# A change to a kernel

A Trainium2 kernel in raw Bass. Each change is traced through the code before it is run; then its result is given, and at the end why.

## The inputs

The reference program's inputs, by name, type and shape:

~~~text
L0_attn_x: float32 [16, 512, 128]
L0_attn_Wq: float32 [128, 128]
L0_attn_bq: float32 [128]
L0_attn_Wk: float32 [128, 128]
L0_attn_bk: float32 [128]
L0_attn_Wv: float32 [128, 128]
L0_attn_bv: float32 [128]
L0_attn_Wo: float32 [128, 128]
L0_attn_bo: float32 [128]
L0_ffn_gate_w: float32 [8, 128]
L0_ffn_w1: float32 [8, 512, 128]
L0_ffn_w2: float32 [8, 128, 512]
L0_ffn_w3: float32 [8, 512, 128]
~~~

## The kernel

This version passes the check below. Parts that the changes do not touch are left out, as marked.

~~~python
from contextlib import ExitStack
import numpy as np
import concourse.bass as bass
from concourse import mybir
P = 128
NB, L, D = 16, 512, 128
NH = 16
DK = D // NH
NT = NB * L
QC = L // P
HG = 4
NG = NH // HG
# ... lines 13 to 18 left out
E, F = 8, 512
# ... lines 20 to 31 left out
EPS = 1e-5
# ... lines 33 to 35 left out
def layer(nc, xT, x, wqT, wkT, wvT, woT, bq, bk, bv, bo, gateT, w1T, w3T, w2T, out):
    f32, bf16, i32 = mybir.dt.float32, mybir.dt.bfloat16, mybir.dt.int32
    ALU, ACT, AXX = mybir.AluOpType, mybir.ActivationFunctionType, mybir.AxisListType.X
# ... lines 39 to 46 left out
    with ctx:
        def sb(name, shape, dt=f32):
            return ctx.enter_context(nc.sbuf_tensor(name + "_sb", shape, dt))
        def sem(name):
            return ctx.enter_context(nc.semaphore(name))
# ... lines 52 to 74 left out
        qk_parts = [sb(f"{n}_parts", [P, PARTS, L], bf16) for n in "qk"]
        VE = [sb(f"values{n}", [P, QC, NH, VW]) for n in range(2)]
        notkey0 = sb("notkey0", [P, 1])
        warm = sb("warm", [P, 1])
        rowmax = [sb(f"rowmax{n}", [P, HG * QC]) for n in range(2)]
        negmax = [sb(f"negmax{n}", [HG * QC, P]) for n in range(2)]
        negmax_parts = [sb(f"negmax_parts{n}", [HG * QC, MR, P], bf16) for n in range(2)]
        TN = sb("TN", [P, NG, L // VW, VW])
        recips = sb("recips", [P, 3, NG * QC * HG])
        T1, T2 = (sb(n, [P, NG, L // VW, DK]) for n in ("T1", "T2"))
        attn = sb("attn", [P, L // VW, NG, DK])
        attnT = sb("attnT", [D, L])
# ... lines 87 to 93 stand in the diff
        eoff = sb("eoff", [P, E])
        top = sb("top", [P, 2, QC])
        mags = sb("magnitudes", [P, QC, E])
        rank = sb("rank", [P, QC])
        H = sb("H", [P, 2, QC, E])
        Hs = sb("Hs", [P, QC, E])
        place = sb("place", [P, QC, E])
        dist = sb("dist", [P, 2, QC, E])
        absl = sb("absl", [P, QC, E])
        factor = sb("factor", [P, 2, QC, E])
        kept = sb("kept", [P, 2, QC, E])
        expd = sb("expd", [P, 2, QC, E])
        wsum = sb("wsum", [P, 2, QC])
        prefix = sb("prefix", [P, 2, QC, E])
        offs = sb("offs", [P, QC + 1, E])
        pos = [sb(f"pos{n}", [P, 2, QC], i32) for n in range(2)]
        dest = sb("dest", [P, 2, QC])
        XE = [sb(f"sent{n}", [P, QC, 2, ROW]) for n in range(2)]
        padrow = sb("padrow", [P, ROW])
        partition = sb("partition", [P, 1])
        tile_no = sb("tile_no", [1, TILES])
        table_words = maxima_sb[1][0:1, :, :].rearrange("p n q -> p (n q)").bitcast(f32)
        table_at = [0]
        def table(words):
            first = table_at[0]
            table_at[0] += words
            return table_words[:, first:table_at[0]]
        expert, row0, woff, tile_step = (table(TILES) for n in range(4))
        cnt, tiles, cum, taken, move, upto, start = (table(E) for n in range(7))
# ... lines 123 to 177 left out
        s_cleared = sem("values_and_rows_cleared")
        s_parts_stored, STORES = [sem(f"{n}_parts_stored") for n in "qk"], (16, 16 * 3)
        s_qk_loaded, UNIT_LOADS = [sem(f"qk_loaded{n}") for n in range(2 * NG)], 16 * 2
        s_maxima_in, MAXIMA_LOADS = [sem(f"maxima_operands_loaded{n}") for n in range(MB)], 16 * 2 * 2
        s_v_step = sem("values_without_key0")
        s_mx_ready, s_mx_done = sem("mx_ready"), sem("mx_done")
        s_m_split, s_m_split_step = sem("m_split"), sem("m_split_step")
        s_m_loaded = [sem(f"m_loaded{n}") for n in range(2)]
        s_ring_ready, s_ring_done = sem("ring_ready"), sem("ring_done")
        s_pv_ready, s_acc_drained = sem("pv_ready"), sem("acc_drained")
        s_norm, s_at = sem("norm_step"), sem("attn_transposed")
# ... lines 189 to 194 stand in the diff
        s_w13, s_w2 = sem("expert_weights_in"), sem("expert_weights_out")
        s_xg = [sem(f"xg_loaded{n}") for n in range(RING)]
        s_xb_in = [sem(f"row_blocks_loaded{n}") for n in range(BRING)]
        s_turned = sem("rows_turned")
        s_up, s_lin, s_silu, s_h = sem("up_ready"), sem("lin_ready"), sem("silu_done"), sem("h_done")
        s_w_copied = sem("tile_weights_copied")
        s_y_ready, s_y = sem("y_ready"), sem("y_drained")
        s_y_out = [sem(f"y_scattered{n}") for n in range(YRING)]
        s_f_in = [sem(f"final_loaded{n}") for n in range(FRING)]
        s_f_step, s_f_rstd, s_f_sum = sem("final_step"), sem("final_rstd"), sem("final_sum")
        s_f_norm = sem("final_norm")
        s_f_stored = [sem(f"final_stored{n}") for n in range(RRING)]
        s_f_vareps = sem("final_vareps")
        UNITS, STEPS = NB * NG, 2 * QC
        PERIODS = range(-2, NB * NG)
        def is_unit(u):
            return 0 <= u < UNITS
        def is_seq(b):
            return 0 <= b < NB
        BEHIND = {(0, 3): ("k1", 2), (1, 3): ("v0", 1), (1, 5): ("v1", 1), (1, 7): ("px", -2),
                  (2, 5): ("wo0", -1), (2, 7): ("wo1", -1), (3, 3): ("q0", 3), (3, 5): ("q1", 3), (3, 7): ("k0", 3)}
# ... lines 216 to 223 stand in the diff
            ring_count += 1
        for p in PERIODS:
            for k in range(STEPS):
                if is_unit(p):
                    ring_at["st", p, 2 * k] = ring_count
                    ring_at["st", p, 2 * k + 1] = ring_count + 1
                    ring_count += 2
                if k == 1 and is_unit(p + 1):
                    ring_at["mT", p + 1] = ring_count
                    ring_count += 1
                if (p, k) in ONCE:
                    ring_at[ONCE[p, k]] = ring_count
                    ring_count += 1
                if p > -2 and (p % NG, k) in BEHIND:
                    name, off = BEHIND[p % NG, k]
                    if is_seq(p // NG + off):
# ... lines 240 to 261 left out
        def score_queries(b, g):
            return q_parts_d[b % 2, :, :, HG * g * L:HG * (g + 1) * L].rearrange("t d q -> (t d) q")\
                .unsqueeze(1).to_broadcast([PARTS * DK, PARTS, HG * L])
# ... lines 265 to 280 left out
            return (s_first_split, 8 - which) if b == 0 else (s_split, split_no(b, which) + 1)
        def halves(t):
            return HALVES if t < FULL else 1
        def rows_in(t):
            return s_xg[t % RING], 16 * (t // RING + 1)
        def blocks_in(t):
            return s_xb_in[t % BRING], 16 * (P // VW) * (t // BRING + 1)
        def blocks(t):
            return XB[t % BRING][:, 0:P * halves(t)]
        def rows_out(t):
            return s_y_out[t % YRING], 16 * sum(halves(n) for n in range(t % YRING, t + 1, YRING))
# ... lines 292 to 298 stand in the diff
            def load_xT(b):
                if is_seq(b - 2):
                    sp.wait_ge(s_ring_ready, ring_at["v1", b - 2] + 1)
                sp.dma_start(xT_sb[b % 2][:, :], xT[:, b * L:(b + 1) * L]).then_inc(s_xT[b % 2], 16)
            load_xT(0)
            sp.dma_start(wk_sb[:, :], wkT).then_inc(s_weights_qk, 16)
            load_xT(1)
            for dst, src in ((wvg_sb[:, 0:D], wvT), (gate_sb[:, :], gateT)):
                sp.dma_start(dst, src).then_inc(s_weights, 16)
            for j in range(HG):
                sp.dma_start(wo_sb[VW * j:VW * (j + 1), :],
                             woT.rearrange("(g j d) n -> j g d n", j=HG, d=DK)[j]).then_inc(s_weights, 16)
            sp.dma_start(bv_sb[:, :], bv.to_broadcast([P, D])).then_inc(s_weights, 16)
            sp.dma_start(bo_sb[:, :], bo.to_broadcast([P, D])).then_inc(s_weights, 16)
            def by_head(planes):
                return planes.rearrange("t d (h q) -> (d h) t q", q=L)
            def load_x(b):
                if is_seq(b - 1):
                    sp.wait_ge(s_ysum, b)
                sp.dma_start(x_sb[:, :, :], x_b[b]).then_inc(s_x, 16)
            def store_parts(b, which):
                sp.wait_ge(*split_done(b, which))
                if is_seq(b - 2):
# ... lines 322 to 387 left out
            for p in PERIODS[1:]:
# ... lines 389 to 391 left out
                if g == 1 and is_seq(b - 1):
                    load_x(b - 1)
                if g == 1 and is_seq(b + 2):
# ... lines 395 to 403 left out
                if UNITS - 2 * NG < p <= UNITS - NG:
                    load_weights(p - 1, s_w13, (W1, w1T), (W3, w3T))
                elif p > UNITS - NG:
# ... lines 407 to 414 left out
            sp.wait_ge(s_pv_ready, UNITS - NG)
            sp.wait_ge(s_mx_ready, QC * UNITS)
# ... lines 417 to 433 left out
            for t in range(TILES + 2):
                if t == 2:
                    load_weights(UNITS - 1, s_w2, (W2, w2T))
# ... lines 437 to 449 left out
            sp.wait_ge(s_pv_ready, UNITS)
# ... lines 451 to 468 left out
        def _(pe):
# ... lines 470 to 511 left out
            def behind(name, b):
# ... lines 513 to 531 left out
                                                start=True, stop=True)
                elif name in ("v0", "v1"):
                    for i in range(QC // 2):
                        c = QC // 2 * int(name[1:]) + i
                        last = nc.tensor.matmul(bank[:, (D + E) * i:(D + E) * (i + 1)], xT_sb[b % 2][:, P * c:P * (c + 1)],
                                                wvg_sb[:, :], start=True, stop=True)
                elif name in ("wo0", "wo1"):
                    pe.wait_ge(s_at, b + 1)
                    if b == 0:
                        pe.wait_ge(s_ring_done, ring_at["gw", 0] + 1)
                    for i in range(QC // 2):
                        c = QC // 2 * int(name[2:]) + i
# ... lines 544 to 550 stand in the diff
                last.then_inc(s_ring_ready, 1)
            pe.wait_ge(s_pool_const, 1)
            spare = ones[:, :].bitcast(bf16)
            for n in range(WARMING[0]):
                nc.tensor.matmul(acc_ps[:, 0, 0:2 * P], spare[:, 0:P], spare[:, :], start=True, stop=True)
            for what in BEFORE:
                behind(*what)
            for n in range(WARMING[1]):
                nc.tensor.matmul(acc_ps[:, 0, 0:2 * P], spare[:, 0:P], spare[:, :], start=True, stop=True)
            for p in PERIODS:
                b, g = divmod(p, NG)
                for k in range(STEPS):
# ... lines 563 to 582 left out
                    if p > -2 and (g, k) in BEHIND:
                        name, off = BEHIND[g, k]
                        if is_seq(b + off):
# ... lines 586 to 625 left out
            def beside(t, place):
                if t == 0:
                    for c in (0, 1) if place == 0 else (2, 3):
                        values(UNITS - 1, c)
                if (t, place) in TAIL_RING:
                    behind(*TAIL_RING[t, place])
            pe.wait_ge(s_mx_done, QC * UNITS)
# ... lines 633 to 653 left out
        def _(act):
# ... lines 655 to 673 left out
            def behind(name, b):
# ... lines 675 to 678 left out
                if name in ("q0", "q1", "k0", "k1"):
# ... lines 680 to 682 left out
                    done = nc.scalar.activation(full[which][:, half(name)], bank[:, 0:L // 2], ACT.Identity,
                                                bias=(bq_sb, bk_sb)[which][:, 0:1])
                elif name == "gc":
                    nc.scalar.activation(wvg_sb[:, D:D + E], bank[:, 0:E], ACT.Copy)
                    done = nc.scalar.activation(ysum[:, 0:2, :], bank[:, P:3 * P].rearrange("p (n d) -> p n d", n=2), ACT.Copy)
                elif name == "gw":
                    nc.scalar.activation(wog_sb[:, D:D + E], bank[:, 0:E], ACT.Copy)
                    done = nc.scalar.activation(bog_sb[:, :], bank[:, E:2 * E], ACT.Copy)
                elif name in ("v0", "v1"):
                    chunks = slice(QC // 2 * int(name[1:]), QC // 2 * (int(name[1:]) + 1))
# ... lines 693 to 699 left out
                    nc.scalar.activation(xgate[b % 3][:, chunks, :], rows[:, :, D:D + E], ACT.Copy)
                    done = nc.scalar.activation(VE[b % 2][:, chunks, :, DK:2 * DK],
                                                rows[:, :, 0:D].rearrange("p c (h d) -> p c h d", h=NH), ACT.Copy)
                elif name in ("wo0", "wo1"):
                    chunks = slice(QC // 2 * int(name[2:]), QC // 2 * (int(name[2:]) + 1))
# ... lines 705 to 707 left out
                    done = nc.scalar.activation(attn_out[:, chunks, :], bank[:, 0:QC // 2 * (D + E)]
                                                .rearrange("p (c d) -> p c d", c=QC // 2), ACT.Copy)
                elif name == "px":
                    done = nc.scalar.activation(prefix[:, :, :, :], bank[:, 0:2 * QC * E]
                                                .rearrange("p (s c e) -> p s c e", s=2, c=QC), ACT.Copy)
                done.then_inc(s_ring_done, 1)
            def magnitudes(b):
                act.wait_ge(s_logits, b + 1)
                if b > 0:
                    act.wait_ge(s_rt, RT * b)
                nc.scalar.activation(mags[:, :, :], LL[:, 0, :, :], ACT.Abs).then_inc(s_mags, 1)
            def routing_exp(b):
                act.wait_ge(s_rt, RT * b + 8)
# ... lines 721 to 727 stand in the diff
                if t >= 2:
                    act.wait_ge(s_lin, 2 * (t - 1))
                if t == FIRST:
                    act.wait_ge(s_tab_done, 3)
                expert = act.value_load(woff_i[0:1, t:t + 1], min_val=0, max_val=(E - 1) * F)
                for to, held in ((W1T, W1), (W3T, W3)):
                    nc.scalar.activation(to[t % 2], held[:, bass.ds(expert, F)], ACT.Copy, scale=2.0)\
                      .then_inc(s_w_copied, 1)
            for what in BEFORE:
                behind(*what)
            act.wait_ge(*first_stored(0))
            for r in range(2):
                nc.scalar.dma_start(maxima_rows(QM, 0, r), maxima_queries(0)).then_inc(maxima_in(0)[0], 16)
            for p in PERIODS:
                b, g = divmod(p, NG)
                for k in range(STEPS):
# ... lines 744 to 750 left out
                    if p > -2 and (g, k) in BEHIND:
                        name, off = BEHIND[g, k]
                        if is_seq(b + off):
                            behind(name, b + off)
                    if g == 0 and k % 2 == 1 and is_seq(b - 2):
                        normed_rows(b - 2, k // 2)
                    if (g, k) == (0, 2) and is_seq(b - 2):
                        magnitudes(b - 2)
                    if (g, k) == (0, 6) and is_seq(b - 2):
                        routing_exp(b - 2)
                    if (p, k) == (UNITS - 1, 5):
# ... lines 762 to 765 left out
            for t in range(TILES):
# ... lines 767 to 772 left out
                if t == 0:
                    act.wait_ge(s_pv_ready, UNITS - 1)
# ... lines 775 to 783 left out
                for place in range(2):
                    if (t, place) in TAIL_RING:
                        behind(*TAIL_RING[t, place])
# ... lines 787 to 796 left out
        def _(dve):
# ... lines 798 to 800 left out
            def lead(which):
# ... lines 802 to 805 left out
                V.tensor_tensor(exact[:, :], exact[:, :], parts[:, 0, :], ALU.subtract).then_inc(s_first_split, 1)
                dve.wait_ge(s_first_split, n + 2)
                V.tensor_copy(parts[:, 1, :], exact[:, :]).then_inc(s_first_split, 1)
            def rest(which):
                exact, parts = full[which], qk_parts[which]
                dve.wait_ge(s_first_split, 6 + (which == 0))
                V.tensor_tensor(parts[:, 2, :], exact[:, :], parts[:, 1, :], ALU.subtract).then_inc(s_first_split, 1)
# ... lines 813 to 817 left out
            def maxima(u, c):
# ... lines 819 to 822 left out
                V.tensor_reduce(rowmax[u % 2][:, :].rearrange("p (j c) -> p j c", c=QC)[:, :, c], mx_ps[:, :, :], axis=AXX,
                                op=ALU.max, negate=True).then_inc(s_mx_done, 1)
            def sums_by_query(u):
                b, g = divmod(u, NG)
                if g == 0 and b > 0:
                    dve.wait_ge(s_norm, NORM * (b - 1) + 7)
# ... lines 829 to 831 left out
            def second_sums(b):
                dve.wait_ge(s_acc_drained, NG * (b + 1))
                dve.wait_ge(s_norm, NORM * b)
                V.scalar_tensor_tensor(out=recips[:, 1, :], in0=SUMS[:, :, 2 * DK], scalar=1e-9, in1=SUMS[:, :, 2 * DK + 1],
                                       op0=ALU.mult, op1=ALU.max).then_inc(s_norm, 1)
            def reciprocals(b):
                dve.wait_ge(s_norm, NORM * b + 2)
                V.reciprocal(recips[:, 0, :], recips[:, 0, :]).then_inc(s_norm, 1)
            def attn_to_rows(b):
                dve.wait_ge(s_norm, NORM * (b + 1))
                if b > 0:
                    dve.wait_ge(s_ring_ready, ring_at["wo1", b - 1] + 1)
# ... lines 844 to 857 stand in the diff
                return x.unsqueeze(2).to_broadcast([P, QC, E])
            def per_choice(x):
                return x.unsqueeze(1).to_broadcast([P, 2, QC, E])
            def route(rb, step):
                par = rb % 2
                def rt(n):
                    dve.wait_ge(s_rt, RT * rb + n)
                if step in (0, 6):
                    if step == 0:
                        dve.wait_ge(s_logits, rb + 1)
                    rt(step)
                    s = step // 6
                    done = V.tensor_reduce(top[:, s, :], LL[:, s, :, :], axis=AXX, op=ALU.max)
                elif step in (1, 7):
                    rt(step)
                    s = step // 6
                    done = V.scalar_tensor_tensor(out=dist[:, s, :, :], in0=LL[:, s, :, :], scalar=-1.0,
                                                  in1=per_chunk(top[:, s, :]), op0=ALU.mult, op1=ALU.add)
                elif step in (2, 8):
                    rt(step)
                    done = V.scalar_tensor_tensor(out=absl[:, :, :], in0=dist[:, step // 6, :, :], scalar=0.0,
                                                  in1=rev[:, :, :], op0=ALU.is_equal, op1=ALU.mult)
                elif step in (3, 9):
                    rt(step)
                    done = V.tensor_reduce(rank[:, :], absl[:, :, :], axis=AXX, op=ALU.max)
                elif step in (4, 10):
                    rt(step)
                    done = V.tensor_tensor(H1 if step == 4 else H2, absl[:, :, :], per_chunk(rank[:, :]), ALU.is_equal)
                elif step == 5:
# ... lines 887 to 922 stand in the diff
            def tb(ins):
                step_of_tab[0] += 1
                ins.then_inc(s_tab, 1)
                dve.wait_ge(s_tab, step_of_tab[0])
            def whole_tiles(n, rows):
                tb(V.tensor_copy(tabi[:, :], n))
                tb(V.tensor_scalar(tabi[:, :], tabi[:, :], rows.bit_length() - 1, None, ALU.logical_shift_right))
                tb(V.tensor_copy(tiles, tabi[:, :]))
            def running_sum():
                of, into = padded[:, 0, :], padded[:, 1, :]
                tb(V.tensor_copy(of[:, E:2 * E], tiles))
                for shift in (1, 2):
                    tb(V.tensor_tensor(into[:, E:2 * E], of[:, E:2 * E], of[:, E - shift:2 * E - shift], ALU.add))
                    of, into = into, of
                tb(V.tensor_tensor(cum, of[:, E:2 * E], of[:, E - 4:2 * E - 4], ALU.add))
            def tile_places(first, last):
                ge, gn = tile_by_expert(first, last)
                which = slice(first, last)
                def by_tile(x):
                    return x.unsqueeze(1).to_broadcast([1, last - first, E])
                tb(V.tensor_scalar(move, tiles, -1.0, None, ALU.mult))
                tb(V.tensor_tensor(move, move, start, ALU.subtract))
                tb(V.tensor_tensor(move[:, 0:E - 1], move[:, 0:E - 1], start[:, 1:E], ALU.add))
                tb(V.tensor_tensor(ge, tile_no[:, 0:last - first].unsqueeze(2).to_broadcast([1, last - first, E]),
                                   by_tile(cum), ALU.is_ge))
                tb(V.tensor_reduce(expert[:, which], ge, axis=AXX, op=ALU.add))
            def tile_steps(first, last):
                ge, gn = tile_by_expert(first, last)
                no = tile_step[:, 0:last - first]
                tb(V.tensor_tensor(gn, ge, move.unsqueeze(1).to_broadcast([1, last - first, E]), ALU.mult))
                tb(V.tensor_reduce(no, gn, axis=AXX, op=ALU.add))
            def tile_rows(first, last, rows):
                which = slice(first, last)
                no = tile_step[:, 0:last - first]
                tb(V.tensor_tensor(no, tile_no[:, 0:last - first], no, ALU.add))
                tb(V.tensor_tensor(no, no, start[:, 0:1].to_broadcast([1, last - first]), ALU.add))
                tb(V.tensor_scalar(row0[:, which], expert[:, which], float(REGION), None, ALU.mult))
                tb(V.scalar_tensor_tensor(out=row0[:, which], in0=no, scalar=float(rows), in1=row0[:, which],
                                          op0=ALU.mult, op1=ALU.add))
                tb(V.tensor_copy(row0_i[:, which], row0[:, which]))
                tb(V.tensor_scalar(woff[:, which], expert[:, which], float(E - 1), float(F), ALU.min, ALU.mult))
                V.tensor_copy(woff_i[:, which], woff[:, which]).then_inc(s_tab_done, 1)
            def take(n):
                tb(V.tensor_scalar(upto, cum, float(n), None, ALU.min))
                tb(V.tensor_tensor(upto[:, 1:E], upto[:, 1:E], cum[:, 0:E - 1], ALU.subtract))
                tb(V.tensor_scalar(upto, upto, 0.0, None, ALU.max))
                tb(V.tensor_tensor(taken, taken, upto, ALU.add))
            def first_tables():
                dve.wait_ge(*stored(NB - 1, 0))
                dve.wait_ge(s_offs, OFFS * ROUTED + 1)
# ... lines 973 to 975 left out
                tb(V.tensor_tensor(cnt, offs[0:1, 0, :], eoff[0:1, :], ALU.subtract))
                whole_tiles(cnt, TK)
                running_sum()
                tile_places(0, FIRST)
            def full_by_expert():
                tb(V.tensor_tensor(cnt, offs[0:1, QC, :], eoff[0:1, :], ALU.subtract))
                whole_tiles(cnt, TK)
                tb(V.tensor_tensor(tiles, tiles, taken, ALU.subtract))
                tb(V.tensor_copy(start, taken))
                running_sum()
            def rest_by_expert():
                tb(V.tensor_scalar_add(cnt, cnt, float(P - 1)))
                whole_tiles(cnt, P)
# ... lines 989 to 995 stand in the diff
                    if k == 0 and is_unit(p - 2):
                        sums_by_query(p - 2)
                    if k % 2 == 0 and is_unit(p + 2):
                        maxima(p + 2, k // 2)
                    if is_seq(b - 1):
                        if (g, k) == (1, 0):
                            second_sums(b - 1)
                        elif (g, k) == (1, 2):
                            reciprocals(b - 1)
                        elif (g, k) == (2, 2):
# ... lines 1006 to 1014 stand in the diff
                    if is_seq(b - 2) and (g, k) in ROUTE and (p, k) not in LAST_ROUTES:
                        for step in ROUTE[g, k]:
                            route(b - 2, step)
                    if (g, k) == (3, 0) and is_seq(b - 1):
                        ln_stats(b - 1, range(0, 2))
                    if (p, k) == (UNITS - 2, 2):
                        first_tables()
                    if (p, k) == (UNITS - 1, 6):
                        for at in LAST_ROUTES:
                            for step in ROUTE[at[0] % NG, at[1]]:
                                route(NB - 3, step)
                        take(FIRST)
            def tail(t):
                if t == 0:
                    for step in range(0, 9):
                        route(NB - 2, step)
                    sums_by_query(UNITS - 2)
# ... lines 1032 to 1055 stand in the diff
                elif t == 22:
                    full_by_expert()
                elif t == 24:
                    tile_places(FIRST, FULL)
                    tile_steps(FIRST, FULL)
                elif t == 26:
                    tile_rows(FIRST, FULL, TK)
                elif t == 28:
                    take(FULL - FIRST)
                elif t == 30:
                    rest_by_expert()
                elif t == 32:
# ... lines 1068 to 1079 left out
            for t in range(TILES + 1):
# ... lines 1081 to 1086 left out
                if is_tile(t - 1):
# ... lines 1088 to 1091 left out
                    for w in range(halves(t - 1)):
                        at = TK * ((t - 1) % 2) + D * w
                        row = XG[(t - 1) % RING][:, w, :]
                        last = V.scalar_tensor_tensor(out=YO[(t - 1) % YRING][:, w, :], in0=y_ps[:, at:at + D],
                                                      scalar=row[:, D + 1:D + 2], in1=row[:, 0:D],
                                                      op0=ALU.mult, op1=ALU.add)
                    last.then_inc(s_y, 1)
                if is_tile(t):
                    dve.wait_ge(s_silu, t + 1)
                    n = P * halves(t)
                    for s in range(2):
                        part = slice(FC // 2 * s, FC // 2 * (s + 1))
                        dve.wait_ge(s_lin, 2 * t + s + 1)
                        V.tensor_tensor(HH[t % 2][:, part, 0:n], lin_ps[:, part, 0:n], SG[t % 2][:, part, 0:n], ALU.mult)\
                         .then_inc(s_h, 1)
            for b in range(NB):
# ... lines 1108 to 1115 left out
                for c in range(QC):
                    dve.wait_ge(s_f_step, 2 * QC * b + c + 1)
                    V.bn_aggr(f_meanvar[:, n, c, :], f_stats[:, n, c, :]).then_inc(s_f_step, 1)
                dve.wait_ge(s_f_step, 2 * QC * (b + 1))
                V.tensor_scalar(f_vareps[:, n, :], f_meanvar[:, n, :, 1], EPS, None, ALU.add)\
                 .then_inc(s_f_vareps, 1)
        @block.gpsimd
        def _(pool):
# ... lines 1124 to 1134 left out
            cst(G.tensor_scalar(centre[:, :], ident[:, :], -1.0 / D, 2.0, ALU.add, ALU.mult))
# ... lines 1136 to 1140 left out
            cst(G.tensor_scalar(eoff[:, :], eoff[:, :], 64.0, None, ALU.mult))
# ... lines 1142 to 1151 left out
            def split_negmax(u):
# ... lines 1153 to 1157 left out
                G.tensor_tensor(negmax_parts[u % 2][:, 1, :], negmax[u % 2][:, :], negmax_parts[u % 2][:, 0, :],
                                ALU.subtract).then_inc(s_m_split, 1)
            def split_lead(b, which):
# ... lines 1161 to 1168 left out
                G.tensor_tensor(exact[:, :], exact[:, :], parts[:, 0, :], ALU.subtract).then_inc(s_split_step, 1)
            def split_rest(b, which):
# ... lines 1171 to 1175 left out
                G.tensor_tensor(parts[:, 2, :], exact[:, :], parts[:, 1, :], ALU.subtract).then_inc(s_split, 1)
            def values_with_bias(b):
# ... lines 1178 to 1181 left out
                G.tensor_tensor(VEb[:, :, :, 0:DK], VEb[:, :, :, DK:2 * DK],
                                bv_sb[:, :].rearrange("p (h d) -> p h d", h=NH).unsqueeze(1)
                                           .to_broadcast([P, QC, NH, DK]), ALU.add).then_inc(s_v_step, 1)
            def values_without_key0(b):
                VEb = VE[b % 2]
                pool.wait_ge(s_v_step, 3 * b + 1)
                G.tensor_scalar(VEb[:, 0, :, DK:2 * DK], VEb[:, 0, :, 0:DK], notkey0[:, 0:1], None,
                                ALU.mult).then_inc(s_v_step, 1)
# ... lines 1190 to 1195 left out
            def per_head(n):
                return recips[:, n, :].unsqueeze(2).to_broadcast([P, NG * L // VW, DK])
            def product_of_sums(b):
                pool.wait_ge(s_norm, NORM * b + 1)
                G.tensor_tensor(product, second, z, ALU.mult).then_inc(s_norm, 1)
            def normalise_second(b):
                pool.wait_ge(s_norm, NORM * b + 3)
                G.tensor_tensor(inverse2, product, z, ALU.mult).then_inc(s_norm, 1)
                pool.wait_ge(s_norm, NORM * b + 4)
                G.tensor_tensor(product, product, second, ALU.mult).then_inc(s_norm, 1)
                G.tensor_tensor(by_head(T2), SUMS[:, :, DK:2 * DK], per_head(2), ALU.mult).then_inc(s_norm, 1)
            def normalise_first(b):
                pool.wait_ge(s_norm, NORM * b + 6)
                G.tensor_tensor(by_head(T1), SUMS[:, :, 0:DK], per_head(0), ALU.mult).then_inc(s_norm, 1)
            def normalised_sum(b):
                pool.wait_ge(s_norm, NORM * b + 7)
                if b > 0:
                    pool.wait_ge(s_at, b)
                G.tensor_tensor(attn[:, :, :, :].rearrange("p c g d -> p g c d"), T1[:, :, :, :], T2[:, :, :, :],
                                ALU.add).then_inc(s_norm, 1)
            def add_bo(b):
# ... lines 1217 to 1219 left out
                G.tensor_tensor(x_sb[:, :, :], x_sb[:, :, :],
                                bo_sb[:, :].unsqueeze(1).to_broadcast([P, QC, D]), ALU.add).then_inc(s_xb, 1)
            def residual(b):
                pool.wait_ge(s_ring_done, ring_at["wo1", b] + 1)
                if b > 0:
                    pool.wait_ge(s_logits, b)
                G.tensor_tensor(pregate[:, :, :], attn_out[:, :, D:D + E], xgate[b % 3][:, :, :], ALU.add)\
                 .then_inc(s_pre, 1)
                pool.wait_ge(s_xb, b + 1)
                if b > 0:
                    pool.wait_ge(s_sent_step, SENT_STEPS * b)
                G.tensor_tensor(ysum[:, :, :], attn_out[:, :, 0:D], x_sb[:, :, :], ALU.add).then_inc(s_ysum, 1)
            def inverse_deviation(b):
                pool.wait_ge(s_ln, LN * (b + 1))
                if b > 0:
# ... lines 1235 to 1256 stand in the diff
                G.tensor_copy(second, first).then_inc(s_sent_step, 1)
                G.tensor_copy(XE[b % 2][:, :, :, D].bitcast(i32).rearrange("p c s -> p s c"), dest[:, :, :])\
                 .then_inc(s_sent_step, 1)
                pool.wait_ge(s_sent_step, SENT_STEPS * b + QC + 2)
# ... lines 1261 to 1268 stand in the diff
                    pool.wait_ge(s_offs, OFFS * b)
                G.tensor_copy(offs[:, 0, :], offs[:, QC, :] if b > 0 else eoff[:, :]).then_inc(s_offs, 1)
# ... lines 1271 to 1276 stand in the diff
                for c in chunks:
                    G.indirect_dma_start(rows_d, bass.IndirectOffsetOnAxis(ap=pos[b % 2][:, s, c:c + 1], axis=0),
                                         XE[b % 2][:, c, s, :], None).then_inc(s_scattered, 16)
            def store_spare_rows():
                r = E * REGION
                G.dma_start(rows_d[r:r + E * TK, :].rearrange("(e p) w -> p e w", p=P),
                            padrow[:, :].unsqueeze(1).to_broadcast([P, E * HALVES, ROW])).then_inc(s_scattered, 16)
            def clear(n):
                cst(G.memset(VE[n][:, :, :, :], 0.0))
                cst(G.memset(VE[n][:, :, :, 2 * DK:2 * DK + 2], 1.0))
                cst(G.tensor_scalar(VE[n][:, 0, :, 2 * DK + 1], VE[n][:, 0, :, 2 * DK + 1], notkey0[:, 0:1],
                                    None, ALU.mult))
                G.memset(XE[n][:, :, :, :], 0.0).then_inc(s_cleared, 1)
            def beside_reduction(p, w):
                if is_unit(p + 2):
                    pool.wait_ge(s_mx_ready, QC * (p + 2) + w + 1)
            def chunk(n):
                return n // QC, range(n % QC, n % QC + 1)
            def scatter_chunk(b, n):
                if is_seq(b):
# ... lines 1297 to 1304 left out
            beside_reduction(-1, 1)
# ... lines 1306 to 1308 left out
            for p in PERIODS[2:]:
# ... lines 1310 to 1312 left out
                if g == 0:
                    beside_reduction(p, 0)
                    if is_seq(b + 2):
                        split_lead(b + 2, 0)
                    beside_reduction(p, 1)
# ... lines 1318 to 1320 left out
                    beside_reduction(p, 2)
                    if is_seq(b + 2):
                        split_rest(b + 2, 0)
                    beside_reduction(p, 3)
                    if is_seq(b + 2):
                        split_lead(b + 2, 1)
                    scatter_chunk(b - 3, 1)
                elif g == 1:
                    beside_reduction(p, 0)
                    if is_seq(b - 2):
                        finish_sent(b - 2)
                    scatter_chunk(b - 3, 2)
                    beside_reduction(p, 1)
                    if is_unit(p + 1):
                        split_negmax(p + 1)
                    if is_seq(b - 1):
                        product_of_sums(b - 1)
                    scatter_chunk(b - 3, 3)
                    beside_reduction(p, 2)
# ... lines 1340 to 1345 stand in the diff
                elif g == 2:
                    beside_reduction(p, 0)
                    if is_seq(b - 1):
                        normalised_sum(b - 1)
                    scatter_chunk(b - 3, 5)
                    beside_reduction(p, 1)
                    if is_unit(p + 1):
                        split_negmax(p + 1)
                    if is_seq(b - 2):
                        count_rows(b - 2)
                    beside_reduction(p, 2)
                    if is_seq(b + 2):
                        split_rest(b + 2, 1)
                    scatter_chunk(b - 3, 6)
                    beside_reduction(p, 3)
                    if is_seq(b - 1):
                        add_bo(b - 1)
                    scatter_chunk(b - 3, 7)
                else:
                    beside_reduction(p, 0)
                    if is_seq(b - 1):
                        residual(b - 1)
                    beside_reduction(p, 1)
                    if is_unit(p + 1):
                        split_negmax(p + 1)
                    if is_seq(b + 1):
                        values_with_bias(b + 1)
# ... lines 1373 to 1379 stand in the diff
                        for s in range(2):
# ... lines 1381 to 1386 stand in the diff
                    product_of_sums(b)
                    normalise_second(b)
                    normalise_first(b)
                    normalised_sum(b)
                elif t == 2:
                    count_rows(b - 1)
                elif t == 4:
                    finish_sent(b - 1)
                elif t == 5:
                    residual(b)
                elif t == 7:
# ... lines 1398 to 1406 left out
            for t in range(TILES):
                tail(t)
                pool.wait_ge(s_y, t + 1)
                for w in range(halves(t)):
                    G.indirect_dma_start(y_d, bass.IndirectOffsetOnAxis(
                        ap=XG[t % RING][:, w, D:D + 1].bitcast(i32), axis=0), YO[t % YRING][:, w, :], None,
                        bounds_check=2 * NT - 1, oob_is_err=False).then_inc(s_y_out[t % YRING], 16)
            for b in range(NB):
# ... lines 1415 to 1418 left out
                G.tensor_scalar(f_negmean[:, n, :], f_meanvar[:, n, :, 0], -1.0, None, ALU.mult).then_inc(s_f_rstd, 1)
# ... lines 1420 to 1422 left out
                G.tensor_tensor(f_shift[:, n, :], f_negmean[:, n, :], f_rstd[:, n, :], ALU.mult).then_inc(s_f_rstd, 1)
# ... lines 1424 to 1453 left out
~~~

## The check

Each version is built for the chip and then run in the instruction-level simulator with its race detector on. The run must end, and the outputs must be finite and agree with the reference within bounds. A version can fail by a data race, a semaphore race, a deadlock, NaN or inf, wrong values, a read of memory that it has not written, or a refusal by the build. The simulator fills memory that was never written with NaN and refuses most reads of bytes that still belong to an earlier tile. The race detector takes semaphore waits and drains, with what follows from them, as order. Queue order serves between TensorE's matmuls and transposes, except in the row-tile case below; on another engine it does not order a compute instruction's write after an earlier compute instruction's read, whatever the distance. It also counts as data races, when nothing orders them, two engines on one PSUM bank and 32-partition quadrant, reads included; two matmuls from different row tiles of one tiling mode into one bank and quadrant; and two Pool instructions in which different Q7 cores both read or both write the same 16 partitions, the cores being counted from each operand's start partition. A wait on an engine's compute instruction covers its earlier compute instructions. Most reads of SBUF or PSUM bytes last written under another tensor's name are refused, padding included.

## Change 1, to the kernel above

~~~diff
--- before.py
+++ after.py
@@ -87,7 +87,7 @@
         attn_out = sb("attn_out", [P, QC, D + E])
         ysum = sb("ysum", [P, QC, D])
         stats = sb("stats", [P, QC, 6])
-        meanvar = sb("meanvar", [P, QC, 2])
+        twice_mean, twice_var, apart, apart2 = (sb(n, [P, QC]) for n in ("twice_mean", "twice_var", "apart", "apart2"))
         minushalf, rstd, shift = (sb(n, [P, QC]) for n in ("minushalf", "rstd", "shift"))
         LL = sb("logits", [P, 2, QC, E])
         rev = sb("rev", [P, QC, E])
@@ -189,6 +189,8 @@
         s_xb, s_ysum = sem("x_plus_bo"), sem("residual_sum")
         s_ln, s_rstd = sem("ln_step"), sem("rstd_done")
         s_rt, s_expd, s_offs = sem("route_step"), sem("expd_done"), sem("offsets_step")
+        s_chosen = sem("chosen_halves_added")
+        s_place, s_places = sem("place_added"), sem("places_by_choice")
         s_sent_step, s_scattered = sem("sent_x"), sem("scattered")
         s_tab, s_tab_done = sem("table_step"), sem("table_done")
         s_ends, s_pad = sem("expert_ends"), sem("padding_stored")
@@ -216,8 +218,8 @@
         BEFORE = (("q0", 0), ("q1", 0), ("k0", 0), ("k1", 0))
         ONCE = {(-2, 1): ("gc", 0), (-2, 2): ("gw", 0), (-2, 3): ("v0", 0), (-2, 4): ("v1", 0), (-2, 5): ("q0", 1),
                 (-2, 6): ("q1", 1), (-2, 7): ("k0", 1), (-1, 0): ("k1", 1)}
-        ROUTE = {(0, 0): range(0, 3), (0, 2): range(3, 6), (0, 4): range(6, 9), (1, 0): range(9, 10), (1, 4): range(10, 13),
-                 (2, 0): range(13, 16), (2, 4): range(16, 19), (3, 0): range(19, 20)}
+        ROUTE = {(0, 0): range(0, 3), (0, 2): range(3, 6), (0, 4): range(6, 9), (1, 0): range(9, 10), (1, 4): range(10, 12),
+                 (2, 0): range(12, 14), (2, 4): range(14, 16), (3, 4): range(16, 17)}
         ring_at, ring_count = {}, 0
         for what in BEFORE:
             ring_at[what] = ring_count
@@ -292,7 +294,7 @@
         def is_tile(t):
             return 0 <= t < TILES
         SPARE, SENT = 16, 16 * 2 * QC
-        NORM, LN, RT, SENT_STEPS, OFFS = 8, 2 * QC, 20, QC + 3, QC + 1
+        NORM, LN, RSTD, RT, SENT_STEPS, OFFS = 8, QC, 9, 17, QC + 3, QC + 1
         block = ctx.enter_context(nc.Block())
         @block.sync
         def _(sp):
@@ -544,7 +546,7 @@
                         last = nc.tensor.matmul(bank[:, (D + E) * i:(D + E) * (i + 1)], attnT[:, P * c:P * (c + 1)],
                                                 wog_sb[:, :], start=True, stop=True)
                 elif name == "px":
-                    pe.wait_ge(s_rt, RT * b + 12)
+                    pe.wait_ge(s_chosen, b + 1)
                     nc.tensor.matmul(bank[:, 0:QC * E], upper[:, :], Hs[:, :, :], start=True, stop=True)
                     last = nc.tensor.matmul(bank[:, QC * E:2 * QC * E], ones[:, :], Hs[:, :, :],
                                             start=True, stop=True)
@@ -721,7 +723,7 @@
                 nc.scalar.activation(expd[:, :, :, :], dist[:, :, :, :], ACT.Exp, scale=-1.0).then_inc(s_expd, 1)
             def normed_rows(b, c):
                 if c == 0:
-                    act.wait_ge(s_rstd, 4 * (b + 1))
+                    act.wait_ge(s_rstd, RSTD * (b + 1))
                 nc.scalar.activation(XE[b % 2][:, c, 0, 0:D], ysum[:, c, :], ACT.Identity, scale=rstd[:, c:c + 1],
                                      bias=shift[:, c:c + 1]).then_inc(s_sent_step, 1)
             def copy_weights(t):
@@ -844,14 +846,10 @@
                 V.transpose(attnT[:, :], attn[:, :, :, :].rearrange("p c g d -> p (c g d)")).then_inc(s_at, 1)
             def ln_stats(b, chunks):
                 dve.wait_ge(s_ysum, b + 1)
+                if b > 0:
+                    dve.wait_ge(s_rstd, RSTD * (b - 1) + 3)
                 for c in chunks:
                     V.bn_stats(stats[:, c, :], ysum[:, c, :]).then_inc(s_ln, 1)
-            def ln_moments(b, chunks):
-                if b > 0:
-                    dve.wait_ge(s_rstd, 4 * b)
-                for c in chunks:
-                    dve.wait_ge(s_ln, LN * b + c + QC)
-                    V.bn_aggr(meanvar[:, c, :], stats[:, c, :]).then_inc(s_ln, 1)
             H1, H2 = H[:, 0, :, :], H[:, 1, :, :]
             L1, L2 = LL[:, 0, :, :], LL[:, 1, :, :]
             def per_chunk(x):
@@ -887,36 +885,27 @@
                     rt(step)
                     done = V.scalar_tensor_tensor(out=L2, in0=H1, scalar=-BIG, in1=L1, op0=ALU.mult, op1=ALU.add)
                 elif step == 11:
-                    rt(step)
-                    done = V.tensor_tensor(Hs[:, :, :], H1, H2, ALU.add)
-                elif step == 12:
                     dve.wait_ge(s_mags, rb + 1)
                     done = V.tensor_tensor(factor[:, :, :, :], per_choice(mags[:, :, :]),
                                            top[:, :, :].unsqueeze(3).to_broadcast([P, 2, QC, E]), ALU.max)
-                elif step == 13:
+                elif step == 12:
                     rt(step)
                     done = V.scalar_tensor_tensor(out=kept[:, :, :, :], in0=factor[:, :, :, :], scalar=JITTER2,
                                                   in1=dist[:, :, :, :], op0=ALU.mult, op1=ALU.is_ge)
-                elif step == 14:
+                elif step == 13:
                     rt(step)
                     dve.wait_ge(s_expd, rb + 1)
                     done = V.tensor_tensor(factor[:, :, :, :], kept[:, :, :, :], expd[:, :, :, :], ALU.mult)
-                elif step == 15:
+                elif step == 14:
                     rt(step)
                     done = V.tensor_reduce(wsum[:, :, :], factor[:, :, :, :], axis=AXX, op=ALU.add)
-                elif step == 16:
+                elif step == 15:
                     rt(step)
                     if is_seq(rb - 2):
                         dve.wait_ge(s_scattered, SPARE + SENT * (rb - 1))
                     done = V.reciprocal(XE[par][:, :, :, D + 1].rearrange("p c s -> p s c"), wsum[:, :, :])
-                elif step == 17:
-                    dve.wait_ge(s_offs, OFFS * (rb + 1))
-                    done = V.tensor_tensor(place[:, :, :], prefix[:, 0, :, :], offs[:, 0:QC, :], ALU.add)
-                elif step == 18:
-                    rt(step)
-                    done = V.tensor_tensor(factor[:, :, :, :], H[:, :, :, :], per_choice(place[:, :, :]), ALU.mult)
-                elif step == 19:
-                    rt(step)
+                elif step == 16:
+                    dve.wait_ge(s_places, rb + 1)
                     done = V.tensor_reduce(pos[par][:, :, :], factor[:, :, :, :], axis=AXX, op=ALU.max)
                 done.then_inc(s_rt, 1)
             step_of_tab = [0]
@@ -989,7 +978,7 @@
                 tb(V.tensor_scalar(start, taken, float(HALVES), None, ALU.mult))
                 tb(V.tensor_tensor(tiles, tiles, start, ALU.subtract))
                 running_sum()
-            LAST_ROUTES = ((UNITS - 2, 4), (UNITS - 1, 0))
+            LAST_ROUTES = ((UNITS - 2, 4), (UNITS - 1, 4))
             for p in PERIODS:
                 b, g = divmod(p, NG)
                 for k in range(STEPS):
@@ -1006,9 +995,6 @@
                             attn_to_rows(b - 1)
                         elif (g, k) == (3, 2):
                             ln_stats(b - 1, range(2, 4))
-                            ln_moments(b - 1, range(0, 1))
-                        elif (g, k) == (3, 4):
-                            ln_moments(b - 1, range(1, 4))
                     if (p, k) == (UNITS - 1, 0):
                         tile_steps(0, FIRST)
                         tile_rows(0, FIRST, TK)
@@ -1032,24 +1018,22 @@
                 elif t == 1:
                     sums_by_query(UNITS - 1)
                     second_sums(NB - 1)
-                    for step in range(9, 14):
+                    for step in range(9, 13):
                         route(NB - 2, step)
                 elif t == 2:
                     reciprocals(NB - 1)
-                    for step in range(14, 17):
+                    for step in range(13, 16):
                         route(NB - 2, step)
                 elif t == 4:
-                    for step in range(17, 20):
-                        route(NB - 2, step)
+                    route(NB - 2, 16)
                     attn_to_rows(NB - 1)
                 elif t == 7:
                     ln_stats(NB - 1, range(QC))
-                    ln_moments(NB - 1, range(QC))
                 elif t in (12, 13):
-                    for step in range(0, 8) if t == 12 else range(8, 14):
+                    for step in range(0, 8) if t == 12 else range(8, 13):
                         route(NB - 1, step)
                 elif t in (15, 19):
-                    for step in range(14, 17) if t == 15 else range(17, 20):
+                    for step in range(13, 16) if t == 15 else range(16, 17):
                         route(NB - 1, step)
                 elif t == 20:
                     V.tensor_copy(end_i[:, :], offs[0:1, QC, :]).then_inc(s_ends, 1)
@@ -1235,22 +1219,30 @@
                     pool.wait_ge(s_sent_step, SENT_STEPS * (b - 1) + QC)
                 if b >= 2:
                     pool.wait_ge(s_scattered, SPARE + SENT * (b - 1))
-                G.tensor_scalar(rstd[:, :], meanvar[:, :, 1], EPS, 4.0, ALU.add, ALU.mult).then_inc(s_rstd, 1)
-                pool.wait_ge(s_rstd, 4 * b + 1)
+                n = RSTD * b
+                G.tensor_tensor(twice_mean[:, :], stats[:, :, 1], stats[:, :, 4], ALU.add).then_inc(s_rstd, 1)
+                G.tensor_tensor(twice_var[:, :], stats[:, :, 2], stats[:, :, 5], ALU.add).then_inc(s_rstd, 1)
+                G.tensor_tensor(apart[:, :], stats[:, :, 1], stats[:, :, 4], ALU.subtract).then_inc(s_rstd, 1)
+                pool.wait_ge(s_rstd, n + 3)
+                G.tensor_scalar(twice_var[:, :], twice_var[:, :], 4.0 / D, 4.0 * EPS, ALU.mult, ALU.add).then_inc(s_rstd, 1)
+                G.tensor_tensor(apart2[:, :], apart[:, :], apart[:, :], ALU.mult).then_inc(s_rstd, 1)
+                pool.wait_ge(s_rstd, n + 5)
+                G.tensor_tensor(rstd[:, :], twice_var[:, :], apart2[:, :], ALU.add).then_inc(s_rstd, 1)
+                pool.wait_ge(s_rstd, n + 6)
                 pool.wait_ge(s_pre, 2 * b + 1)
                 G.tensor_tensor(pregate[:, :, :], pregate[:, :, :],
                                 bog_sb[:, :].unsqueeze(1).to_broadcast([P, QC, E]), ALU.add).then_inc(s_pre, 1)
                 G.tensor_tensor(rstd[:, :], rstd[:, :], minushalf[:, :], ALU.pow).then_inc(s_rstd, 1)
-                pool.wait_ge(s_rstd, 4 * b + 2)
+                pool.wait_ge(s_rstd, n + 7)
                 pool.wait_ge(s_pre, 2 * b + 2)
                 if b > 0:
                     pool.wait_ge(s_rt, RT * b)
                     pool.wait_ge(s_mags, b)
                 G.tensor_tensor(LL[:, 0, :, :], pregate[:, :, :],
                                 rstd[:, :].unsqueeze(2).to_broadcast([P, QC, E]), ALU.mult).then_inc(s_logits, 1)
-                G.tensor_tensor(shift[:, :], meanvar[:, :, 0], rstd[:, :], ALU.mult).then_inc(s_rstd, 1)
-                pool.wait_ge(s_rstd, 4 * b + 3)
-                G.tensor_scalar(shift[:, :], shift[:, :], -1.0, None, ALU.mult).then_inc(s_rstd, 1)
+                G.tensor_tensor(shift[:, :], twice_mean[:, :], rstd[:, :], ALU.mult).then_inc(s_rstd, 1)
+                pool.wait_ge(s_rstd, n + 8)
+                G.tensor_scalar(shift[:, :], shift[:, :], -0.5, None, ALU.mult).then_inc(s_rstd, 1)
             def finish_sent(b):
                 first, second = XE[b % 2][:, :, 0, 0:D], XE[b % 2][:, :, 1, 0:D]
                 pool.wait_ge(s_sent_step, SENT_STEPS * b + QC)
@@ -1261,8 +1253,6 @@
                 G.tensor_scalar(dest[:, :, :], dest[:, :, :], float(L), None, ALU.add).then_inc(s_sent_step, 1)
             def count_rows(b):
                 pool.wait_ge(s_ring_done, ring_at["px", b] + 1)
-                if b > 0:
-                    pool.wait_ge(s_rt, RT * (b - 1) + 18)
                 if b == ROUTED + 1:
                     pool.wait_ge(s_tab_done, 1)
                 if b > 0:
@@ -1271,6 +1261,15 @@
                 for c in range(QC):
                     pool.wait_ge(s_offs, OFFS * b + 1 + c)
                     G.tensor_tensor(offs[:, c + 1, :], offs[:, c, :], prefix[:, 1, c, :], ALU.add).then_inc(s_offs, 1)
+                pool.wait_ge(s_offs, OFFS * (b + 1))
+                G.tensor_tensor(place[:, :, :], prefix[:, 0, :, :], offs[:, 0:QC, :], ALU.add).then_inc(s_place, 1)
+                pool.wait_ge(s_place, b + 1)
+                pool.wait_ge(s_rt, RT * b + 15)
+                G.tensor_tensor(factor[:, :, :, :], H[:, :, :, :], place[:, :, :].unsqueeze(1).to_broadcast([P, 2, QC, E]),
+                                ALU.mult).then_inc(s_places, 1)
+            def chosen(b):
+                pool.wait_ge(s_rt, RT * b + 11)
+                G.tensor_tensor(Hs[:, :, :], H[:, 0, :, :], H[:, 1, :, :], ALU.add).then_inc(s_chosen, 1)
             def scatter(b, s, chunks=range(QC)):
                 pool.wait_ge(s_rt, RT * (b + 1))
                 pool.wait_ge(s_sent_step, SENT_STEPS * (b + 1))
@@ -1340,6 +1339,8 @@
                     if is_seq(b - 1):
                         normalise_second(b - 1)
                     beside_reduction(p, 3)
+                    if is_seq(b - 2):
+                        chosen(b - 2)
                     if is_seq(b - 1):
                         normalise_first(b - 1)
                     scatter_chunk(b - 3, 4)
@@ -1373,7 +1374,6 @@
                     beside_reduction(p, 2)
                     if is_seq(b + 1):
                         values_without_key0(b + 1)
-                    beside_reduction(p, 3)
                     if is_seq(b - 1):
                         inverse_deviation(b - 1)
                     if b == NB - 1:
@@ -1381,6 +1381,8 @@
                             scatter(b - 2, s)
             def tail(t):
                 b = NB - 1
+                if t in (0, 12):
+                    chosen(NB - 2 if t == 0 else b)
                 if t == 0:
                     add_bo(b)
                 elif t == 1:
~~~

### Trace

1. The diff, in order.
- Buffers: `meanvar` goes; `twice_mean`, `twice_var`, `apart` and `apart2`, each [P, QC], come (about 32 bytes net per partition).
- Semaphores: `s_chosen`, `s_place`, `s_places` are added.
- `ROUTE` is re-cut for 17 steps, with step 16 at (3, 4).
- Constants: LN 8 to 4, RSTD = 9, RT 20 to 17.
- PE: `px` waits on `s_chosen`.
- ACT: `normed_rows` waits `RSTD * (b + 1)`.
- DVE: `ln_stats` gains a wait; `ln_moments` goes; the Hs, place and factor products leave `route`.
- `LAST_ROUTES` becomes ((UNITS-2, 4), (UNITS-1, 4)); the tail ranges move.
- Pool: `inverse_deviation` combines `stats`; `count_rows` computes `place` and `factor` and drops one wait; `chosen` is new; one `beside_reduction(p, 3)` goes; the tail calls `chosen`.

2. Layer-norm counts. `s_rstd` rises for twice_mean, twice_var, apart (3), scaled twice_var, apart2 (5), rstd sum (6), pow (7), shift (8), shift (9). For b = 0 the waits are 3, 5, 6, 7, 8 and ACT's is 9; for b = 15 the base is 135 and ACT's is 144. `s_ln` rises QC = 4 per sequence, so `LN * (b + 1)` is 4, and 64 at the end. Every count agrees.

3. Can `stats` be overwritten while Pool reads it? `ln_stats(b)` waits `RSTD * (b - 1) + 3`, the third and last reader of b - 1. Pool's reads of b wait for all four `bn_stats`. `twice_var` and `apart2` are last read at +6 and `twice_mean` at +8, each waited for in the previous call. `rstd` and `shift` wait for `SENT_STEPS * (b - 1) + QC`, ACT's last read. Ordered.

4. Arithmetic. If words 1 and 4 are the half means and words 2 and 5 count times variance over 64 elements each, then 4(var + EPS) = 4·sum/D + (m1 - m2)² + 4·EPS, as written. `shift` is twice_mean · rstd · -0.5, the old value. The Trainium skill does not say what the six words hold; nothing printed contradicts this reading. All operands are SBUF fp32 with 128 partitions, and Pool touches no PSUM.

5. `chosen(b)` waits `RT * b + 11`, that is, steps 0 to 10; step 10 writes H2. Its previous reader of `Hs`, PE's `px` of b - 1, was covered by `count_rows(b - 1)` waiting on `s_ring_done`. DVE reaches step 10 at (1, 4) and PE needs `s_chosen` at (1, 7). In the middle periods this is satisfied.

6. Is `factor` safe with two writers? Pool writes it after `RT * b + 15`, so step 14's read is over. Step 16 waits `s_places` at b + 1. The next sequence's step 11 has no `rt`, but waits `s_mags`, and `magnitudes` waits `RT * b`, which includes step 16 of the previous sequence. `H` is protected likewise, as step 16 follows `s_places` and later steps wait on `s_rt`. The dropped wait on the previous `offs` reader is replaced by Pool's own waits: `count_rows(b - 1)` waits for `s_place`, and `chosen(b)` waits beyond step 16 of b - 1.

7. Can the new wait in `count_rows` always be met? Take a middle trip: p = 22, b = 5, g = 2, Pool runs `count_rows(3)`:
`pool.wait_ge(s_rt, RT * b + 15)` gives 17·3 + 15 = 66. DVE at (2, 0) runs steps 12 and 13, reaching 51 + 14 = 65. At (2, 4) it runs steps 14 and 15, reaching 67. Met within the same period, and step 16 at (3, 4) then takes `s_places`.

8. Last trip: UNITS = 64, so p = 62 is b = 15, g = 2. Pool runs `count_rows(13)` and waits for 17·13 + 15 = 236. DVE at (62, 0) runs steps 12 and 13 of route(13): 221 + 14 = 235. At (62, 4) the condition `(p, k) not in LAST_ROUTES` is false, because LAST_ROUTES holds (62, 4). Steps 14 and 15 are skipped there. They run only in the block `if (p, k) == (UNITS - 1, 6)`, at (63, 6).

9. Does DVE get from (62, 4) to (63, 6) without Pool? At (63, 0) stands
`if (g, k) == (3, 0) and is_seq(b - 1): ln_stats(b - 1, range(0, 2))`, with `dve.wait_ge(s_ysum, b + 1)`. Here b - 1 = 14, so it waits for `s_ysum` 15. The only printed increment of `s_ysum` is at the end of `residual(b)`, once per sequence, and `residual(14)` is called by Pool in its `else` branch (g = 3) of p = 63. That comes after `count_rows(13)` in Pool's program of p = 62.

10. The circle: Pool at p = 62 waits for `s_rt` 236; its producer, DVE's step 14 of route(13), stands behind DVE's wait for `s_ysum` 15; that is produced by Pool's `residual(14)`, behind the stalled wait. Engine waits hold the stream on each side, and `s_rt` is raised only by `route`. Could an earlier `first_tables` or another route call supply 236? Only `done.then_inc(s_rt, 1)` raises it, and `tail` is still later. No.

11. Did the earlier code have this circle? Its `count_rows(13)` waited `RT * (b - 1) + 18`, a count of route(12), already reached; deferring steps 16 to 19 cost Pool nothing until `inverse_deviation(14)`, after `residual(14)`. The new wait on the same sequence's step 14, together with deferral of ROUTE[2, 4], creates it.

12. Remaining places. Removing `beside_reduction(p, 3)` drops only a pacing wait on `s_mx_ready`. In the tail, Pool's `chosen(14)` at t = 0 needs DVE's step 10 at its t = 1; DVE's tile 1 needs `s_y`-independent work, though the PE tail lines are left out. This place is never reached.

13. Weighing. The layer-norm and buffer accesses close by counts. The circle of steps 8 to 10 depends on no timing: `s_rt` stops at 235 and `s_ysum` at 14 on every schedule. No race or bad value was found ahead of it. The forecast is a hang near the end of the main loop.

Verdict before the run: it deadlocks (chance of passing: 3 in 100).

### Result

The version deadlocked.

~~~text
DeadlockException: Deadlock detected!
simulate(): machine quiescent with 6 timeline(s) still parked — deadlock:
  Core 0: DVE waits for PL, PL waits for DVE.
  Core 0: DVE is stuck at I-20105 (EventSemaphore, just before kernel.py:852): residual_sum (Sem147) is 14 and must be >= 15. PL I-23982 (TensorTensor, kernel.py:1215) would add 1, but comes 11 instructions after I-23964, where PL is stuck; 1 more instruction would add to it.
  Core 0: PL is stuck at I-23964 (TensorTensor, kernel.py:1268): route_step (Sem150) is 235 and must be >= 236. DVE I-20113 (TensorReduce, kernel.py:901) would add 1, but comes 6 instructions after I-20105, where DVE is stuck; 36 more instructions would add to it.
  Core 0: PE is stuck at I-9552 (EventSemaphore, just before kernel.py:596): rows_turned (Sem174) is 0 and must be >= 1. DVE I-20129 (StreamTranspose, kernel.py:1062) would add 1, but comes 15 instructions after I-20105, where DVE is stuck; 77 more instructions would add to it.
  Core 0: SP is stuck at I-1116 (DMACopy, kernel.py:320): residual_sum (Sem147) is 14 and must be >= 15. PL I-23982 (TensorTensor, kernel.py:1215) would add 1, but comes 11 instructions after I-23964, where PL is stuck; 1 more instruction would add to it.
  Core 0: ACT is stuck at I-16936 (EventSemaphore, just before kernel.py:720): logits_done (Sem106) is 14 and must be >= 15. PL I-24002 (TensorTensor, kernel.py:1241) would add 1, but comes 24 instructions after I-23964, where PL is stuck; 1 more instruction would add to it.
~~~

## Trying a fix

Steps 8 to 10 found it: PL at 1268 sees `route_step` 235 of 236, DVE at 852 `residual_sum` 14 of 15. Steps 14 and 15 must run at (62, 4), so `LAST_ROUTES` must hold only (UNITS - 1, 4); the product needs step 14 first, so its wait stays.

~~~diff
--- before.py
+++ after.py
@@ -979,5 +979,5 @@
                 tb(V.tensor_tensor(tiles, tiles, start, ALU.subtract))
                 running_sum()
-            LAST_ROUTES = ((UNITS - 2, 4), (UNITS - 1, 4))
+            LAST_ROUTES = ((UNITS - 1, 4),)
             for p in PERIODS:
                 b, g = divmod(p, NG)
~~~

DVE then reaches 236 and 237 in period 62, before its wait for `residual(14)`; `count_rows(13)` finishes and step 16 at (63, 6) brings 238, which `inverse_deviation(14)` needs. Step 15's scatter wait covers sequences up to 11, issued long before. The risk is in the tail: `chosen` waits for DVE one tile ahead, and left-out lines place `count_rows(15)` and the ring products. Their printed counts close, so a pass is likely. Chance of passing: 85 in 100.

The patched version passed the check.

The run confirms that with steps 14 and 15 back at (62, 4) the circle is gone and the tail ends; the patched version was not run on a chip. The patch cures the fault and gives up only the deferral of those two steps. "must run at (62, 4)" is too strong: it is enough that step 14 runs before the `s_ysum` wait at (63, 0), or that the product gets its own buffer and its wait for step 14 is dropped. The forecast said that the tail rested partly on left-out lines.

## Why change 1 failed

The deciding rule comes from the code and the message: each engine is held at a wait whose increment lies behind the other's wait. Before the change `count_rows(13)` waited for `RT * (b - 1) + 18`, which is 20·12 + 18 = 258, a count of `route(12)`, so the deferral did no harm. A chip would hang too: the Trainium skill's page on debugging hangs lists unsatisfiable semaphore waits as a cause.

The trace in hindsight. The forecast was right. Steps 8 to 10 decided it, and they hold.

Step 4 rested on a reading of the six words of `bn_stats`; the patched version keeps that arithmetic, so its values are within bounds in the simulator. Step 12 rested on left-out lines for the tail's `chosen(14)`; the patched version keeps that too and ends. The removed `beside_reduction(p, 3)` also stays removed. The trace named no second fault, and the run showed none.

To carry over. When work moves to another engine and gains a wait on the same sequence's step, check that wait in the last periods where the producer's steps are deferred, and see which waits the producer must pass first.
